# A change to a kernel

A Trainium2 kernel in raw Bass. Each change is traced through the code before it is run; then its result is given, and at the end why.

## The inputs

From the reference program:

~~~python
kernel_name = 'mk_xattn_ffn_d1_seqx_r2_0e7031'
~~~

The reference program's inputs, by name, type and shape:

~~~text
x: float32 [16, 256, 512]
ctx_1024: float32 [16, 256, 512]
L0_xattn_wq: float32 [512, 512]
L0_xattn_wk: float32 [512, 512]
L0_xattn_wv: float32 [512, 512]
L0_xattn_wo_w: float32 [512, 512]
L0_xattn_wo_b: float32 [512]
L0_ffn_W_in: float32 [512, 2048]
L0_ffn_b_in: float32 [2048]
L0_ffn_W_out: float32 [2048, 512]
L0_ffn_b_out: float32 [512]
~~~

## The kernel

This version passes the check below. Parts that the changes do not touch are left out, as marked.

~~~python
from contextlib import ExitStack
import numpy as np
import concourse.bass as bass
from concourse import mybir
ACT = mybir.ActivationFunctionType
ALU = mybir.AluOpType
AX_X = mybir.AxisListType.X
F32 = mybir.dt.float32
F32R = mybir.dt.float32r
BF16 = mybir.dt.bfloat16
F16 = mybir.dt.float16
I32 = mybir.dt.int32
ABSMAX = bass.bass_isa.ReduceOp.absmax
P = 128
NB, S, D = 16, 256, 512
H, DK = 16, 32
FF = 2048
TOK = NB * S
KC = D // P
NC4 = H // KC
WINDOW = 128
# ... lines 22 to 28 stand in the diff
SUB = TT // P
KEPT = 2
SPILT = NT - KEPT
# ... lines 32 to 41 stand in the diff
LN1_STATS = 5
def folded(a, axis):
    return np.concatenate(np.split(a, 2, axis)[:1] + [np.flip(np.split(a, 2, axis)[1], axis)], axis)
def constants():
    half = D // 2
    inv = (1.0 / np.float32(10000.0) ** (np.arange(half, dtype=np.float32) / np.float32(half))).astype(np.float32)
    ang = np.arange(S, dtype=np.float32)[None, :] * inv[:, None]
    cos, sin = folded(np.cos(ang).astype(np.float32), 1), folded(np.sin(ang).astype(np.float32), 1)
# ... lines 50 to 65 stand in the diff
    ctx_cols = ctx_d.rearrange("(c p) t -> p c t", p=P)
    x1_d = nc.dram_tensor("x1_scratch", [TOK, D], F32, kind="Internal").ap()
# ... lines 68 to 74 stand in the diff
    with ExitStack() as ctx:
        def sem(name):
            return ctx.enter_context(nc.semaphore(name))
        def sb(name, shape, dt=F32, where=ctx):
            return where.enter_context(nc.sbuf_tensor(name, shape, dt))
        win_int = sb("win_int", [P, KC, FF], BF16)
        ident = sb("ident", [P, P])
# ... lines 82 to 90 left out
        pa = ExitStack()
        w_hi, w_lo = {}, {}
# ... lines 93 to 95 left out
        rope = sb("rope", [P, 2, 2, S], F32, pa)
        mask = sb("mask", [P, 3 * P], F32, pa)
        sel = sb("sel", [P, H], F32, pa)
        wo_b = sb("wo_b", [P, D], F32, pa)
        q_st = sb("q_st", [P, H, S], F32R, pa)
        k_st = sb("k_st", [P, H, S], F32R, pa)
        part_hi = {n: sb(n + "_hi", [P, KC, S], F32R, pa) for n in ("q", "k")}
        part_lo = {n: sb(n + "_lo", [P, KC, S], F32R, pa) for n in ("q", "k")}
        v_sb = sb("v_sb", [P, 2, 2, H, DK], F32, pa)
        probs = sb("probs", [P, SLOTS, 2, S], F32, pa)
        t_hi = sb("t_hi", [P, KC, S], F32R, pa)
        t_lo = sb("t_lo", [P, KC, S], F32R, pa)
        ctx_raw = sb("ctx_raw", [P, KC, S], F32, pa)
# ... lines 109 to 125 stand in the diff
        rstd = sb("rstd", [P, 2], F32, pa)
        nt_t = sb("nt_t", [P, 2], F32, pa)
        nmr = sb("nmr", [P, 2], F32, pa)
        veps2 = roped[:, 0, 0:2 * NB]
        nt_t2 = roped[:, 1, 0:2 * NB]
        dmax = sb("dmax", [P, 2 * NB], F32, pa)
        w_s = sb("w_s", [P, 4], F32, pa)
# ... lines 133 to 155 left out
        bank = [ctx.enter_context(nc.psum_tensor(f"bank{i}", [P, 512], F32)) for i in range(8)]
        ring = bank[0:2]
        third = [bank[i] for i in (0, 1, 6, 0, 1, 6, 0, 1, 0, 1, 2, 0, 1, 2, 0, 1)]
        before = [max([m for m in range(n) if third[m] is third[n]], default=None) for n in range(H)]
        kv_bank = bank[2:4]
# ... lines 161 to 169 stand in the diff
        ctx_in, xln_in, xres_in, win_in, x1_out = (sem(n) for n in ("ctx_in", "xln_in", "xres_in", "win_in", "x1_out"))
        ln1_chain, ln1_root, ln1_norm = sem("ln1_chain"), sem("ln1_root"), sem("ln1_norm")
        ln2_chain, y2_done, dmax_done = sem("ln2_chain"), sem("y2_done"), sem("dmax_done")
        ln2_first, ln2_end = sem("ln2_first"), sem("ln2_end")
        xt_mm, xt_hi, xt_lo = sem("xt_mm"), sem("xt_hi"), sem("xt_lo")
        ot_hi, ot_lo = sem("ot_hi"), sem("ot_lo")
        c_hi, c_lo = sem("c_hi"), sem("c_lo")
        v_mm, o_mm, v_done = sem("v_mm"), sem("o_mm"), sem("v_done")
        qk_mm = {n: sem(n + "_mm") for n in ("q", "k")}
        rope_step = {n: sem(f"rope_{n}_step") for n in ("q", "k")}
        hi_done = {n: sem(n + "_hi_done") for n in ("q", "k")}
# ... lines 181 to 190 stand in the diff
        passed, idle_done = sem("passed"), sem("idle_done")
        b_in_sem = [sem(f"xq_in{i}") for i in range(2)]
        wo_raw_in = [sem(f"wo_raw_in{i}") for i in range(2)]
        bset, bset_pool = sem("bset"), sem("bset_pool")
        z_done, z_round, z_magic, z_magic_act, qt_mm, qt_hi, qt_lo = (
            sem(n) for n in ("z_done", "z_round", "z_magic", "z_magic_act", "qt_mm", "qt_hi", "qt_lo"))
        h_mm, gelu_done, hmax_done = sem("h_mm"), sem("gelu_done"), sem("hmax_done")
        h_out = [sem(f"h_out{i}") for i in range(4)]
        wo_chain, man_done = sem("wo_chain"), sem("man_done")
        cset, cset_pool = sem("cset"), sem("cset_pool")
        h_in = [sem(f"h_in{i}") for i in range(LOADS)]
        xc_in = [sem(f"xc_in{i}") for i in range(2)]
        xc_b = sem("xc_b")
        hint_done, g_done, ghi_done, glo_done, y_mm, y_done = (
            sem(n) for n in ("hint_done", "g_done", "ghi_done", "glo_done", "y_mm", "y_done"))
        y_out = [sem(f"y_out{i}") for i in range(2)]
        ROPE_OPS = 6
        WQ_OPS = 7
        WO_OPS = 8
        AHEAD = 2
# ... lines 211 to 216 stand in the diff
            step(0, 0, False, False, True, True)
            step(1, 1, False, True, True, True)
            for b in range(2, NB - 2):
# ... lines 220 to 222 left out
        def wait(e, s, value):
            if isinstance(value, int) and value <= 0:
                return
            e.wait_ge(s, value)
        def chain(e, s, base, separate=False):
            n = [0]
            def link(ins):
                n[0] += 1
                ins.then_inc(s, 1)
                e.wait_ge(s, base + n[0])
                if separate:
                    apart(e)
            link.count = n
            return link
# ... lines 237 to 239 left out
        def rsqrt(dve, link, v, r, tmp, rounds=3):
# ... lines 241 to 248 left out
        weight_stage = {"wk": v_flat.rearrange("p (c e) -> p c e", c=KC),
# ... lines 250 to 254 left out
        def _(sp):
# ... lines 256 to 272 left out
            def stack_group(n, j, i):
                rows = slice(DK * i, DK * (i + 1))
# ... lines 275 to 278 left out
                for r, part in enumerate({"k": (part_hi, part_lo, part_hi), "q": (part_hi, part_hi, part_lo)}[n]):
                    sp.dma_start(STACKS[n][DK * r:DK * (r + 1), KC * i:KC * (i + 1)].bitcast(F32),
                                 part[n][rows].bitcast(F32)).then_inc(stacked[n][i], 16)
            def stack_max(b):
                sp.wait_ge(mT_done, MAX_COPIES * b + 1)
                for i in range(1, NC4):
                    sp.dma_start(q_st[MROW:P, KC * i:KC * (i + 1)].bitcast(F32),
                                 q_st[MROW:P, 0:1].bitcast(F32).to_broadcast([P - MROW, KC, S])).then_inc(max_stacked[i - 1], 16)
            def load_xq(n, par):
                wait(sp, qt_mm, n - 1)
# ... lines 289 to 291 left out
            sp.dma_start(ident[:], t["c_ident"]).then_inc(ident_in, 16)
            sp.dma_start(sel[:], t["c_sel"]).then_inc(ident_in, 16)
            sp.dma_start(weight_stage["wk"][:, :, 0:S], wsrc["wk"][:, :, 0:S]).then_inc(wk_in[0], 16)
            load_ctx(0)
            sp.dma_start(weight_stage["wk"][:, :, S:D], wsrc["wk"][:, :, S:D]).then_inc(wk_in[1], 16)
            sp.dma_start(weight_stage["wq"], wsrc["wq"]).then_inc(w_in["wq"], 16)
# ... lines 298 to 304 stand in the diff
            load_ctx(1)
            load_win(0)
            sp.wait_ge(w_lo_done, 3)
            sp.dma_start(weight_stage["wo"], wsrc["wo"]).then_inc(w_in["wo"], 16)
            def stack_part(n, i, r, part):
                sp.dma_start(STACKS[n][DK * r:DK * (r + 1), KC * i:KC * (i + 1)].bitcast(F32),
                             part[n][DK * i:DK * (i + 1)].bitcast(F32)).then_inc(stacked[n][i], 16)
# ... lines 312 to 324 left out
                stack_part("q", i, 2, part_lo)
            for i in range(2, NC4):
                stack_part("q", i, 0, part_hi)
# ... lines 328 to 334 stand in the diff
                if has_xt:
                    load_xln(b + 2)
                stack_max(b)
                if has_proj:
# ... lines 339 to 421 left out
        def _(pe):
# ... lines 423 to 427 left out
            def x_transposes(j, s):
# ... lines 429 to 436 left out
                for c in range(KC):
                    mm = pe.transpose(x_bank[s][:, c * P:(c + 1) * P], x_ln[:, s, c * P:(c + 1) * P], ident[:])
                mm.then_inc(xt_mm, 1)
            def v_tile(j, s, chunks=range(KC)):
# ... lines 441 to 446 left out
                for c in chunks:
                    tok = slice(s * P, (s + 1) * P)
                    mm = split3(pv_bank[s][:], (cT_hi[:, c, tok], cT_lo[:, c, tok]),
                                (w_hi["wv"][:, c], w_lo["wv"][:, c]), c == 0, c == KC - 1)
                if chunks[-1] == KC - 1:
                    mm.then_inc(v_mm, 1)
            def qk_tile(j, which, half, cols=(0, 1)):
# ... lines 454 to 456 left out
                elif which == "k":
# ... lines 458 to 460 left out
                    wait(pe, res_done, 2 * (j - 2) + half - 1)
                    if half == 0:
                        wait(pe, exp_done, H * (j - 1) - 2)
                    if j == 1:
                        pe.wait_ge(rope_step["k"], ROPE_OPS)
# ... lines 466 to 473 stand in the diff
                    e = slice((2 * half + a) * P, (2 * half + a + 1) * P)
                    for c in range(KC):
                        mm = split3(dst[:, a * S:(a + 1) * S], (w_hi[w][:, c, e], w_lo[w][:, c, e]),
                                    (src[0][:, c], src[1][:, c]), c == 0, c == KC - 1)
                if cols[-1] == 1:
                    mm.then_inc(qk_mm[which], 1)
            def o_products(j, has_proj):
                for s in range(2):
                    tok = slice(s * P, (s + 1) * P)
                    pe.wait_ge(ot_hi, 2 * j + s + 1)
                    if s == 0:
                        pe.wait_ge(w_lo_done, 5)
                    if has_proj:
                        pe.wait_ge(rope_step["k"], ROPE_OPS * (j + 3))
# ... lines 488 to 494 left out
                    for c in range(KC):
                        mm = pe.matmul(kv_bank[s][:], t_lo[:, c, tok], w_hi["wo"][:, c], start=False, stop=c == KC - 1)
                        if c == KC - 1:
                            mm.then_inc(o_mm, 1)
                        yield
            def scores(b, n):
                if n % KC == 0:
                    for name in ("k", "q"):
                        pe.wait_ge(stacked[name][n // KC], STAGED * (b + 1))
# ... lines 504 to 522 stand in the diff
                    pe.wait_ge(mT_done, MAX_COPIES * b + n // 2 + 1)
# ... lines 524 to 575 stand in the diff
                    pe.wait_ge(rope_step["q"], ROPE_OPS * (b + 2))
                else:
                    pe.wait_ge(wt_done, b)
                dst = q_bank[0][:].bitcast(BF16)
                for c in range(KC):
                    mm = pe.transpose(dst[:, c * P:(c + 1) * P], w_q[:, c * P:(c + 1) * P], ident_b[:])
                mm.then_inc(wt_mm, 1)
# ... lines 583 to 588 left out
            pe.wait_ge(ident_in, 32)
            pe.wait_ge(const_done, CONSTS)
            pe.wait_ge(w_lo_done, 1)
# ... lines 592 to 608 left out
            def step(b, par, has_c, has_o, has_proj, has_xt):
                tiles = [[] for _ in range(H)]
                heavy = o_products(b - 1, has_proj) if has_o else iter(())
                def some(count):
                    for _ in range(count):
                        next(heavy, None)
# ... lines 615 to 624 left out
                    tiles[15] += [lambda: v_tile(b + 1, 1, range(3, KC))]
                tiles[14] += [lambda: some(0)]
                for n in range(H):
# ... lines 628 to 637 stand in the diff
                        clump(b, par, n // KC - 1, has_proj)
                assert next(heavy, "none") == "none"
# ... lines 640 to 654 stand in the diff
                pe.wait_ge(res_done, 2 * j)
                for s in range(2):
                    tok = slice(s * P, (s + 1) * P)
                    pe.wait_ge(ot_hi, 2 * j + s + 1)
                    for c in range(KC):
                        for w in (w_hi, w_lo):
                            pe.matmul(kv_bank[s][:], t_hi[:, c, tok], w["wo"][:, c], start=c == 0 and w is w_hi, stop=False)
                    pe.wait_ge(ot_lo, 2 * j + s + 1)
# ... lines 663 to 675 stand in the diff
                mm.then_inc(qt_mm, 1)
            first_tile()
            pe.wait_ge(res_done, 2 * NB)
# ... lines 679 to 681 left out
            def q_transposes(n, par):
                for u in range(SUB):
                    pe.wait_ge(z_round, SUB * n + u + 1 - SUB)
                    if u == 0:
                        wait(pe, qt_lo, KC * n)
                        wait(pe, qt_hi, KC * n)
                    for c in range(KC):
                        mm = pe.transpose(bank[4 + c][:, u * P:(u + 1) * P], xq[:, par, u, c * P:(c + 1) * P], ident[:])
                mm.then_inc(qt_mm, 1)
            def hidden_chunk(n, par, f):
                wait(pe, gelu_done, FC * n + f - 3)
                for c in range(KC):
                    if f == 0:
                        pe.wait_ge(qt_lo, KC * n + c + 1)
                    for part in (qT_hi, qT_lo):
                        mm = pe.matmul(bank[f % 4][:], win_int[:, c, f * P:(f + 1) * P], part[:, par, c],
                                       start=c == 0 and part is qT_hi, stop=c == KC - 1 and part is qT_lo)
                mm.then_inc(h_mm, 1)
            def first_chunks():
# ... lines 701 to 704 left out
                for f in range(4):
                    for c in range(KC):
                        if f == 0:
                            pe.wait_ge(qt_lo, c + 1)
                        mm = pe.matmul(bank[f][:], win_int[:, c, f * P:(f + 1) * P], qT_lo[:, 0, c], start=False, stop=c == KC - 1)
# ... lines 710 to 726 left out
            def tile_c(i, par, opening=False, closing=False):
# ... lines 728 to 734 left out
                for f in range(FC - 4 if closing else FC):
                    if opening and f == 0:
# ... lines 737 to 740 left out
                        for u in range(SUB):
                            mm = product(f, u, g_lo)
                    else:
                        both(f)
                        for u in range(SUB):
                            product(f, u, g_hi)
                            mm = product(f, u, g_lo)
                    mm.then_inc(y_mm, 1)
                if closing:
                    for group, chunks in (((0, 1), range(FC - 4, FC - 1)), ((0, 1), range(FC - 1, FC)), ((2, 3), range(FC - 4, FC))):
                        for u in group:
                            for f in chunks:
# ... lines 753 to 755 left out
                                mm = product(f, u, g_lo)
# ... lines 757 to 766 left out
        def _(act):
            def split_hi(which, j, src=roped):
                act.wait_ge(rope_step[which], ROPE_OPS * (j + 1))
                for i in range(NC4):
                    wait(act, stacked[which][i], STAGED * j)
                act.copy(part_hi[which][:], src[:]).then_inc(hi_done[which], 1)
            def ctx_hi(j):
                act.wait_ge(ctx_in, 16 * (j + 1))
                wait(act, v_mm, 2 * j)
                act.copy(cT_hi[:], ctx_raw[:]).then_inc(c_hi, 1)
            def root1(j):
                act.wait_ge(ln1_chain, LN1_OPS * j + LN1_STATS)
                act.activation(nt_t[:], veps[:], ACT.Ln).then_inc(ln1_root, 1)
                act.wait_ge(ln1_root, 2 * j + 1)
                act.activation(rstd[:], nt_t[:], ACT.Exp, scale=-0.5).then_inc(ln1_root, 1)
            def norm1(j):
                act.wait_ge(ln1_chain, LN1_OPS * (j + 1))
                for s in range(2):
                    act.activation(x_ln[:, s], x_ln[:, s], ACT.Identity, bias=nmr[:, s:s + 1],
                                   scale=rstd[:, s:s + 1]).then_inc(ln1_norm, 1)
            def lead(src, s, done):
                act.copy(t_hi[:, :, s * P:(s + 1) * P], src[s][:].rearrange("p (c t) -> p c t", c=KC)).then_inc(done, 1)
            def xt_lead(j, s):
                act.wait_ge(xt_mm, 2 * j + s + 1)
                lead(x_bank, s, xt_hi)
            def oT_copy(j, half):
                act.wait_ge(pv_mm, NC4 * j + 2 * (half + 1))
                if half == 0:
# ... lines 795 to 801 stand in the diff
                act.copy(t_hi[:, :, tok], oT[:, :, tok]).then_inc(ot_hi, 1)
            def v_copy(j, par, s):
                act.wait_ge(v_mm, 2 * j + s + 1)
                act.copy(v_sb[:, par, s], pv_bank[s][:].rearrange("p (h d) -> p h d", h=H)).then_inc(v_done, 1)
            def centre(j, s):
                act.wait_ge(ln2_chain, LN2_OPS * j + 3 * s + 2)
                if s == 0:
                    wait(act, dmax_done, 2 * j - 1)
                act.activation(rt[:, s].rearrange("p c t -> p (c t)"), x_res[:, s], ACT.Identity, bias=mv[:, 1, s, 0:1], scale=-1.0).then_inc(y2_done, 1)
# ... lines 811 to 835 stand in the diff
            def wk_hi(half):
                act.wait_ge(wk_in[half], 16)
                e = slice(half * S, (half + 1) * S)
                act.copy(w_hi["wk"][:, :, e], weight_stage["wk"][:, :, e]).then_inc(w_hi_done, 1)
            act.preload_act_table_set("natural_log_exp_and_others")
            root1(0)
            wk_hi(0)
# ... lines 843 to 849 stand in the diff
            act.wait_ge(ident_in, 32)
            act.copy(k_st[MROW:P], sel[MROW:P].rearrange("p (h o) -> p h o", o=1).to_broadcast([P - MROW, H, S])).then_inc(sel_done, 1)
            split_hi("k", 0, oT)
            weight_hi("wo")
            split_hi("q", 0)
            v_copy(0, 0, 0)
            v_copy(0, 0, 1)
            ctx_hi(1)
            root1(1)
# ... lines 859 to 884 stand in the diff
                        root1(b + 2)
                    if n in (8, 9, 10, 11) and not has_proj:
                        first_tile(n - 8)
                oT_copy(b, 0)
                if has_o:
# ... lines 890 to 893 left out
                act.copy(win_int[:, :, bass.ds(b * P, P)],
                         q_bank[0][:].bitcast(BF16)[:, 0:D].rearrange("p (c f) -> p c f", c=KC)).then_inc(wt_done, 1)
# ... lines 896 to 904 left out
            def scale_tile(n, par):
                act.wait_ge(b_in_sem[par], 8 * n + (16 if par == 0 else 8))
                for u in range(SUB):
                    col = bass.ds(SUB * n + u, 1)
                    act.activation(xq[:, par, u], xq[:, par, u], ACT.Identity, bias=x_b[:, col],
                                   scale=x_a[:, col]).then_inc(z_done, 1)
# ... lines 911 to 914 left out
            def tile_b(n, par, spilt, more):
                for f in range(FC):
# ... lines 917 to 927 left out
                    act.activation(dst, bank[f % 4][:], ACT.Gelu, bias=b_in[:, f:f + 1],
                                   scale=g_scale[:, f:f + 1]).then_inc(gelu_done, 1)
# ... lines 930 to 981 left out
        def _(dve):
# ... lines 983 to 1018 left out
            def first_tile():
                link = chain(dve, ln2_first, 0)
                for _ in ln2_scales(link, slice(0, SUB)):
                    pass
                assert link.count[0] == FIRST_OPS
            def residual(j, s):
                dve.wait_ge(o_mm, 2 * j + s + 1)
# ... lines 1026 to 1044 stand in the diff
                cos, sin = rope[:, 0], rope[:, 1]
                s = rope_step[which]
                if half == 0:
                    dve.wait_ge(qk_mm[which], 2 * (j + 1))
                    if which == "k":
                        wait(dve, lo_done["q"], KC * j)
                        wait(dve, dmax_done, 2 * (j - 2))
                    elif not first:
                        dve.wait_ge(lo_done["k"], KC * (j + 1))
                dve.tensor_tensor(rt[:, 0], a, (cos, sin)[half], ALU.mult).then_inc(s, 1)
                dve.tensor_tensor(rt[:, 1], b, (sin, cos)[half], ALU.mult).then_inc(s, 1)
                dve.wait_ge(s, base + 2)
                dve.tensor_tensor(dst[:, 2 * half:2 * half + 2], rt[:, 0], rt[:, 1],
                                  (ALU.subtract, ALU.add)[half]).then_inc(s, 1)
                dve.wait_ge(s, base + 3)
            def rest(src, s, lead, count, done):
                dve.wait_ge(lead, count)
                tok = slice(s * P, (s + 1) * P)
                dve.tensor_tensor(t_lo[:, :, tok], src[s][:].rearrange("p (c t) -> p c t", c=KC),
# ... lines 1064 to 1077 stand in the diff
                link(dve.tensor_reduce(w_s[:, 0:1], w_raw[:], AX_X, ALU.max, apply_absolute_value=True))
                link(dve.tensor_scalar(w_s[:, 1:2], w_s[:, 0:1], QMIN, None, ALU.max))
                link(dve.reciprocal(w_s[:, 2:3], w_s[:, 1:2]))
                link(dve.tensor_scalar(w_s[:, 3:4], w_s[:, 2:3], 127.0, None, ALU.mult))
                link(dve.tensor_scalar(w_raw[:], w_raw[:], w_s[:, 3:4], MAGIC, ALU.mult, ALU.add))
                wait(dve, wt_mm, b)
                link(dve.tensor_scalar(w_q[:], w_raw[:], MAGIC, None, ALU.subtract))
                link(dve.tensor_copy(win_amax[:, bass.ds(b, 1)], w_s[:, 1:2]))
                assert link.count[0] == WQ_OPS
# ... lines 1087 to 1097 stand in the diff
            def ctx_rest(c):
                if c == 0:
                    dve.wait_ge(c_hi, 1)
                dve.tensor_tensor(cT_lo[:, c], ctx_raw[:, c], cT_hi[:, c].bitcast(F32), ALU.subtract).then_inc(c_lo, 1)
            def wk_rest(half):
                dve.wait_ge(w_hi_done, half + 1)
                e = slice(half * S, (half + 1) * S)
                dve.tensor_tensor(w_lo["wk"][:, :, e], weight_stage["wk"][:, :, e], w_hi["wk"][:, :, e].bitcast(F32),
                                  ALU.subtract).then_inc(w_lo_done, 1)
            def q_rest(c):
                if c == 0:
                    dve.wait_ge(hi_done["q"], 1)
                dve.tensor_tensor(part_lo["q"][:, c], roped[:, c], part_hi["q"][:, c].bitcast(F32), ALU.subtract).then_inc(lo_done["q"], 1)
            wk_rest(0)
# ... lines 1112 to 1118 stand in the diff
            rotate(0, "k", 0, oT, True)
            rotate(0, "k", 1, oT, True)
            weight_lo(3, "wv")
# ... lines 1122 to 1125 left out
            dve.wait_ge(c_in, 16 * TABLES)
            ln1_stats(1)
            ln1_finish(1)
# ... lines 1129 to 1147 stand in the diff
                    rotate(b + 1, "q", 0)
                    rotate(b + 1, "q", 1)
                if has_o:
                    residual(b - 1, 0)
                    ln2_moments(b - 1, 0)
                if has_xt:
# ... lines 1154 to 1157 left out
                if has_o:
# ... lines 1159 to 1161 left out
                    largest(b - 1, 1)
            steps(dve, step)
            def ot_rest(j, s):
# ... lines 1165 to 1179 stand in the diff
            ln2_moments(NB - 1, 0)
            largest(NB - 1, 0)
            residual(NB - 1, 1)
            ln2_moments(NB - 1, 1)
            link = chain(dve, ln2_end, 0)
            for _ in ln2_scales(link, slice(SUB, 2 * NB)):
# ... lines 1186 to 1217 left out
            def quantise_wout(j, par):
                link = chain(dve, wo_chain, WO_OPS * j)
                col = bass.ds(j, 1)
# ... lines 1221 to 1306 left out
        def _(pool):
# ... lines 1308 to 1312 left out
            def ctx_lo(j, quarter):
                c = quarter
                if quarter == 0:
                    pool.wait_ge(c_hi, j + 1)
                pool.tensor_tensor(cT_lo[:, c], ctx_raw[:, c], cT_hi[:, c].bitcast(F32), ALU.subtract).then_inc(c_lo, 1)
            def ot_rest(j, s):
                pool.wait_ge(ot_hi, 2 * j + s + 1)
                tok = slice(s * P, (s + 1) * P)
                pool.tensor_tensor(t_lo[:, :, tok], oT[:, :, tok], t_hi[:, :, tok].bitcast(F32), ALU.subtract).then_inc(ot_lo, 1)
            def bias_x(j):
                pool.wait_ge(xres_in, 16 * (j + 1))
                for s in range(2):
                    pool.tensor_tensor(x_res[:, s], x_res[:, s], wo_b[:], ALU.add).then_inc(xres_b, 1)
            def band(b, n):
                pool.wait_ge(exp_done, H * b + n + 1)
# ... lines 1328 to 1333 left out
            for c in range(KC):
                ctx_lo(1, c)
            def step(b, par, has_c, has_o, has_proj, has_xt):
                if has_proj:
                    for c in range(KC):
                        split_lo("k", b + 1, c)
                if has_o:
# ... lines 1341 to 1355 stand in the diff
            pool.drain().then_inc(a_done, 1)
            pool.wait_ge(a_done, 4)
            pool.wait_ge(bset, 1)
# ... lines 1359 to 1361 left out
            pool.wait_ge(b_out_in, 16)
            def bias_tile(i, par):
                pool.wait_ge(xc_in[par], 8 * i + (16 if par == 0 else 8))
                for u in range(SUB):
                    pool.wait_ge(hint_done, FC * i + 6 + 2 * u)
                    pool.tensor_tensor(xq[:, par, u], xq[:, par, u], b_out[:], ALU.add).then_inc(xc_b, 1)
# ... lines 1368 to 1394 left out
~~~

## The check

Each version is built for the chip and then run in the instruction-level simulator with its race detector on. The run must end, and the outputs must be finite and agree with the reference within bounds. A version can fail by a data race, a semaphore race, a deadlock, NaN or inf, wrong values, a read of memory that it has not written, or a refusal by the build. The simulator fills memory that was never written with NaN and refuses most reads of bytes that still belong to an earlier tile.

## Change 1, to the kernel above

~~~diff
--- before.py
+++ after.py
@@ -22,7 +22,6 @@
 STACK = P // DK
 MROW = 3 * DK
 SLOTS = 8
-HOT = DK + NC4 - 1
 FC = FF // P
 TT = 512
 NT = TOK // TT
@@ -32,10 +31,10 @@
 EPS = 1e-5
 SCORE_SCALE = float(np.sqrt(DK))
 CONSTS = 3
-TABLES = 4
+TABLES = 3
 QMIN = 1e-8
 MAGIC = 1.5 * 2.0 ** 23
-NEG = float(np.finfo(np.float32).min)
+FAR = float(np.finfo(np.float32).max)
 LOADS = 8
 RSQRT_SEED = float(0x5F3759DF)
 LN1_OPS = 9
@@ -50,16 +49,13 @@
     lay = lambda a: np.ascontiguousarray(a.reshape(2, P, S).transpose(1, 0, 2).reshape(P, 2 * S).astype(np.float32))
     rope = np.stack([lay(cos), lay(sin)], 1)
     q, k = np.arange(S)[:, None], np.arange(S)[None, :]
-    mask = folded(folded(np.where(np.abs(q - k) <= WINDOW, 0.0, NEG).astype(np.float32), 0), 1)
+    mask = folded(folded(np.where(np.abs(q - k) <= WINDOW, 0.0, FAR).astype(np.float32), 0), 1)
     assert not mask[:P, :P].any() and not mask[P:, P:].any()
     mask = np.concatenate([mask[P:], mask[:P, P:]], 1)
-    hot = np.tile((np.arange(HOT) % NC4 == NC4 - 1).astype(np.float32), (P, 1))
-    row, col = np.arange(P)[:, None], np.arange(P)[None, :]
-    pick = np.stack([row == DK * (col // DK) + i for i in range(NC4)], 1).astype(np.float32)
     sel = np.zeros((P, H), np.float32)
     for h in range(H):
         sel[MROW + h, h] = sel[MROW + H + h, h] = 1.0
-    return {"c_rope": rope, "c_mask": mask, "c_sel": sel, "c_hot": hot, "c_pick": pick, "c_ident": np.eye(P, dtype=np.float32)}
+    return {"c_rope": rope, "c_mask": mask, "c_sel": sel, "c_ident": np.eye(P, dtype=np.float32)}
 def build(nc, t):
     x_d, ctx_d, out_d = t["x"], t["ctxT"], t["out"]
     x_rows = x_d.rearrange("(n s p) d -> n p s d", p=P, s=2)
@@ -68,7 +64,6 @@
     x1_rows = x1_d.rearrange("(n s p) d -> n p s d", p=P, s=2)
     x1_tiles = x1_d.rearrange("(n u p) d -> n p u d", p=P, u=SUB)
     out_tiles = out_d.rearrange("(n u p) d -> n p u d", p=P, u=SUB)
-    den_d = nc.dram_tensor("den_scratch", [P // NC4, NC4 * S], F32, kind="Internal").ap()
     hid_d = nc.dram_tensor("hidden_scratch", [SPILT * FC, P, TT], F32, kind="Internal").ap()
     win_rows = t["winT"].rearrange("(j p) d -> j p d", p=P)
     wout_rows = t["wout"].rearrange("(j p) d -> j p d", p=P)
@@ -109,17 +104,18 @@
         cT_hi = sb("cT_hi", [P, KC, S], F32R, pa)
         cT_lo = sb("cT_lo", [P, KC, S], F32R, pa)
         oT = sb("oT", [P, NC4, S], F32, pa)
-        hot = sb("hot", [P, HOT], F32, pa)
-        pick = sb("pick", [P, NC4, P], F32, pa)
         x_ln = sb("x_ln", [P, 2, D], F32, pa)
         x_res = sb("x_res", [P, 2, D], F32, pa)
         rt = sb("rt", [P, 2, 2, S], F32, pa)
         roped = sb("roped", [P, KC, S], F32, pa)
         w_raw = sb("w_raw", [P, D], F32, pa)
         w_q = sb("w_q", [P, D], BF16, pa)
-        row_max = sb("row_max", [P, 2, H], F32, pa)
-        neg_max = sb("neg_max", [P, 2, P], F32, pa)
-        den_r = neg_max[:].rearrange("p a q -> p (a q)")
+        row_min = sb("row_min", [P, 2, H], F32, pa)
+        row_sum = sb("row_sum", [P, 2, H], F32, pa)
+        lse = sb("lse", [P, 2, H], F32, pa)
+        lse_e = sb("lse_e", [P, 2, H], F32, pa)
+        lse_t = sb("lse_t", [P, 2, H], F32, pa)
+        shift = sb("shift", [P, 2, P], F32, pa)
         bn = sb("bn", [P, 2, 2, 6], F32, pa)
         mv = sb("mv", [P, 2, 2, 2], F32, pa)
         veps = sb("veps", [P, 2], F32, pa)
@@ -161,9 +157,7 @@
         q_bank = bank[4:6]
         pv_bank = bank[6:8]
         x_bank = [bank[4], bank[6]]
-        den_bank = q_bank[1]
-        share = probs[:, 0:2].rearrange("p n k q -> p (n k q)")
-        c_in, rope_in, ident_in, pick_in, b_out_in = (sem(n) for n in ("c_in", "rope_in", "ident_in", "pick_in", "b_out_in"))
+        c_in, rope_in, ident_in, b_out_in = (sem(n) for n in ("c_in", "rope_in", "ident_in", "b_out_in"))
         w_in = {n: sem("in_" + n) for n in ("wk", "wq", "wv", "wo")}
         wk_in = [w_in["wk"], sem("in_wk_second")]
         w_hi_done, w_lo_done, const_done, sel_done = sem("w_hi_done"), sem("w_lo_done"), sem("const_done"), sem("sel_done")
@@ -181,10 +175,10 @@
         lo_done = {n: sem(n + "_lo_done") for n in ("q", "k")}
         stacked = {n: [sem(f"{n}_stacked{i}") for i in range(NC4)] for n in ("q", "k")}
         max_stacked = [sem(f"max_stacked{i}") for i in range(1, NC4)]
-        s_mm, max_done, msplit, mT_mm, mT_done = (sem(n) for n in ("s_mm", "max_done", "msplit", "mT_mm", "mT_done"))
+        s_mm, min_done, sum_done, log_done, lse_chain, mT_mm, mT_done = (
+            sem(n) for n in ("s_mm", "min_done", "sum_done", "log_done", "lse_chain", "mT_mm", "mT_done"))
         st_mm, exp_done, p_ready, pv_mm = sem("st_mm"), sem("exp_done"), sem("p_ready"), sem("pv_mm")
-        den_mm, den_done, den_out, share_in, share_mm, oT_out, onorm = (
-            sem(n) for n in ("den_mm", "den_done", "den_out", "share_in", "share_mm", "oT_out", "onorm"))
+        oT_out = sem("oT_out")
         xres_b, res_done = sem("xres_b"), sem("res_done")
         wq_chain, wt_mm, wt_done = sem("wq_chain"), sem("wt_mm"), sem("wt_done")
         a_done = sem("a_done")
@@ -211,6 +205,7 @@
         LN2_OPS = 6
         FIRST_OPS = 13
         MAX_COPIES = 2
+        LSE_OPS = 5
         STAGED = 16 * (STACK - 1)
         STACKS = {"k": k_st, "q": q_st}
         def steps(e, step):
@@ -298,7 +293,6 @@
             sp.dma_start(rope[:].rearrange("p a b s -> p a (b s)"), t["c_rope"]).then_inc(rope_in, 16)
             sp.dma_start(weight_stage["wv"], wsrc["wv"]).then_inc(w_in["wv"], 16)
             sp.dma_start(mask[:], t["c_mask"]).then_inc(c_in, 16)
-            sp.dma_start(hot[:], t["c_hot"]).then_inc(c_in, 16)
             sp.dma_start(wo_b[:], t["wo_b"]).then_inc(c_in, 16)
             sp.dma_start(b_in[:], t["b_in"]).then_inc(c_in, 16)
             load_xln(1)
@@ -328,7 +322,6 @@
                 stack_part("q", i, 1, part_hi)
                 stack_part("q", i, 2, part_lo)
             load_ctx(2)
-            sp.dma_start(pick[:], t["c_pick"]).then_inc(pick_in, 16)
             def step(b, has_o, has_proj, has_xt, has_next):
                 if has_o:
                     load_xres(b - 1)
@@ -466,8 +459,6 @@
                 elif half == 0:
                     pe.wait_ge(xt_hi, 2 * j + 2)
                     pe.wait_ge(xt_lo, 2 * j + 2)
-                else:
-                    wait(pe, den_done, j - 1)
                 dst = (kv_bank if which == "k" else q_bank)[half]
                 w = "w" + which
                 for a in cols:
@@ -504,19 +495,19 @@
                 if n < 2:
                     wait(pe, exp_done, H * b)
                 else:
-                    pe.wait_ge(max_done, 2 * (H * b + n - 1))
+                    pe.wait_ge(sum_done, 2 * (H * b + n - 1))
                 for qb in range(2):
                     mm = pe.matmul(ring[n % 2][:, qb * S:(qb + 1) * S], q_st[0:MROW, n, qb * P:(qb + 1) * P],
                                    k_st[0:MROW, n], start=True, stop=True)
                 mm.then_inc(s_mm, 1)
             def max_transposes(b, has_proj):
-                pe.wait_ge(msplit, 2 * (b + 1))
+                pe.wait_ge(lse_chain, LSE_OPS * (b + 1))
                 if has_proj:
-                    pe.wait_ge(v_done, 2 * (b + 2))
+                    pe.wait_ge(v_done, 2 * (b + 2) - 1)
                 else:
-                    pe.wait_ge(oT_out, 2 * b)
+                    pe.wait_ge(oT_out, 2 * b - 1)
                 for qb in range(2):
-                    mm = pe.transpose(pv_bank[1][:, qb * P:(qb + 1) * P], neg_max[:, qb], ident[:])
+                    mm = pe.transpose(pv_bank[0][:, qb * P:(qb + 1) * P], shift[:, qb], ident[:])
                 mm.then_inc(mT_mm, 1)
             def scores_t(b, n, has_o, has_proj):
                 if n in (0, 2):
@@ -524,52 +515,37 @@
                 elif n % KC == 0:
                     pe.wait_ge(max_stacked[n // KC - 1], 16 * (b + 1))
                 if n < 2:
-                    pe.wait_ge(max_done, 2 * H * (b + 1))
+                    pe.wait_ge(sum_done, 2 * H * (b + 1))
                 elif n == 10 and has_o:
                     pe.wait_ge(res_done, 2 * (b - 1) + 1)
                 elif n == 10:
                     pe.wait_ge(rope_step["k"], ROPE_OPS * (b + 2))
-                elif n == 2 and has_proj:
-                    pe.wait_ge(v_done, 2 * (b + 2) - 1)
-                elif n == 2:
-                    pe.wait_ge(oT_out, 2 * b - 1)
                 if before[n] is not None:
                     pe.wait_ge(exp_done, H * b + before[n] + 1)
                 for kb in range(2):
                     mm = pe.matmul(third[n][:, kb * S:(kb + 1) * S], k_st[:, n, kb * P:(kb + 1) * P],
                                    q_st[:, n], start=True, stop=True)
                 mm.then_inc(st_mm, 1)
-            def weighted(b, par, i, kb):
+            def weighted(b, par, i, kb, has_proj):
                 if kb == 0:
                     pe.wait_ge(p_ready, H * b + KC * (i + 1))
                     if i == 0:
                         pe.wait_ge(v_done, 2 * (b + 1))
                         pe.wait_ge(exp_done, H * b + 6)
                     elif i == 2:
-                        pe.wait_ge(mT_done, MAX_COPIES * (b + 1))
+                        if has_proj:
+                            pe.wait_ge(v_done, 2 * (b + 2))
+                        else:
+                            pe.wait_ge(oT_out, 2 * b)
                 for c in range(KC):
                     n = KC * i + c
                     mm = pe.matmul(pv_bank[i // 2][DK * c:DK * (c + 1), (i % 2) * S:(i % 2 + 1) * S],
                                    v_sb[:, par, kb, n], probs[:, n % SLOTS, kb], start=kb == 0, stop=kb == 1)
                 if kb == 1:
                     mm.then_inc(pv_mm, 1)
-            def denominators(b, i, kb, has_proj):
-                if i == 0 and kb == 0:
-                    wait(pe, den_done, b)
-                    if has_proj:
-                        pe.wait_ge(rope_step["q"], ROPE_OPS * (b + 2))
-                one_hot = hot[:, NC4 - 1 - i:NC4 - 1 - i + DK]
-                for c in range(KC):
-                    n = KC * i + c
-                    mm = pe.matmul(den_bank[DK * c:DK * (c + 1), 0:S], one_hot, probs[:, n % SLOTS, kb],
-                                   start=i == 0 and kb == 0, stop=i == NC4 - 1 and kb == 1)
-                if kb == 1:
-                    mm.then_inc(den_mm, 1)
             def clump(b, par, i, has_proj):
                 for kb in range(2):
-                    weighted(b, par, i, kb)
-                for kb in range(2):
-                    denominators(b, i, kb, has_proj)
+                    weighted(b, par, i, kb, has_proj)
             def w_transposes(b, has_proj):
                 pe.wait_ge(wq_chain, WQ_OPS * (b + 1))
                 if has_proj:
@@ -628,10 +604,10 @@
                     scores(b, n)
                     for tile in tiles[n]:
                         tile()
-                some(7)
+                some(12)
                 max_transposes(b, has_proj)
                 some(4)
-                for n, count in enumerate((1, 2, 2, 2, 1, 1, 1, 0, 1, 1, 0, 0, 1, 0, 0, 0)):
+                for n, count in enumerate((1, 1, 1, 1, 1, 0, 1, 0, 1, 0, 0, 0, 1, 0, 0, 0)):
                     scores_t(b, n, has_o, has_proj)
                     some(count)
                     if n in (7, 11, 15):
@@ -640,15 +616,6 @@
                 w_transposes(b, has_proj)
                 clump(b, par, NC4 - 1, has_proj)
             steps(pe, step)
-            def last_shares():
-                pe.wait_ge(pick_in, 16)
-                pe.wait_ge(exp_done, H * NB)
-                for s in range(2):
-                    pe.wait_ge(den_done, NB + s)
-                    for i in range(NC4):
-                        mm = pe.matmul(ring[s][:, i * P:(i + 1) * P], pick[:, i], den_r[:, s * P:(s + 1) * P],
-                                       start=True, stop=True)
-                    mm.then_inc(share_mm, 1)
             def last_products():
                 j = NB - 1
                 pe.wait_ge(w_lo_done, 5)
@@ -663,13 +630,11 @@
                     for c in range(KC):
                         mm = pe.matmul(kv_bank[s][:], t_lo[:, c, tok], w_hi["wo"][:, c], start=False, stop=c == KC - 1)
                     mm.then_inc(o_mm, 1)
-            last_shares()
             last_products()
             def first_tile():
                 pe.wait_ge(z_done, SUB)
                 pe.wait_ge(wt_done, NB)
                 pe.wait_ge(oT_out, 2 * NB)
-                pe.wait_ge(den_done, NB + 1)
                 for u in range(SUB):
                     for c in range(KC):
                         mm = pe.transpose(bank[4 + c][:, u * P:(u + 1) * P], xq[:, 0, u, c * P:(c + 1) * P], ident[:])
@@ -795,7 +760,9 @@
                     wait(act, ot_lo, 2 * j)
                 act.copy(oT[:, 2 * half:2 * half + 2].rearrange("p i t -> p (i t)"), pv_bank[half][:]).then_inc(oT_out, 1)
             def ot_lead(j, s, has_q):
-                act.wait_ge(onorm, 2 * (j + 1) if j < NB - 1 else 2 * j + s + 1)
+                act.wait_ge(oT_out, 2 * (j + 1))
+                if s == 0:
+                    wait(act, o_mm, 2 * j)
                 if s == 0 and has_q:
                     act.wait_ge(qk_mm["q"], 2 * (j + 3))
                 tok = slice(s * P, (s + 1) * P)
@@ -811,25 +778,34 @@
             def max_copy(b, i, c=slice(0, KC)):
                 act.wait_ge(mT_mm, b + 1)
                 act.copy(q_st[MROW:P, KC * i + c.start:KC * i + c.stop, :],
-                         pv_bank[1][MROW:P, 0:S].rearrange("p (o t) -> p o t", o=1).to_broadcast([P - MROW, c.stop - c.start, S])).then_inc(mT_done, 1)
+                         pv_bank[0][MROW:P, 0:S].rearrange("p (o t) -> p o t", o=1).to_broadcast([P - MROW, c.stop - c.start, S])).then_inc(mT_done, 1)
             def softmax_exp(b, n):
                 act.wait_ge(st_mm, H * b + n + 1)
                 if n % KC == 0:
-                    wait(act, den_mm, NC4 * b + n // KC - 1)
+                    wait(act, pv_mm, NC4 * b + n // KC - 1)
                 act.activation(probs[:, n % SLOTS].rearrange("p k q -> p (k q)"), third[n][:], ACT.Exp,
-                               scale=SCORE_SCALE).then_inc(exp_done, 1)
+                               scale=-1.0).then_inc(exp_done, 1)
             def first_tile(u):
                 act.wait_ge(b_in_sem[0], 16)
                 act.wait_ge(ln2_first, FIRST_OPS)
                 act.activation(xq[:, 0, u], xq[:, 0, u], ACT.Identity, bias=ln2_b[:, u:u + 1],
                                scale=ln2_r[:, u:u + 1]).then_inc(z_done, 1)
-            def store_sums(j):
-                act.wait_ge(den_done, j + 1)
-                act.dma_start(den_d.rearrange("m (i s) -> (m i) s", s=S), den_r).then_inc(den_out, 16)
-            def spread_shares(j):
-                act.wait_ge(den_out, 16 * (j + 1))
-                rows = den_d.rearrange("m (o e) -> m o e", o=1).to_broadcast([P // NC4, NC4, NC4 * S])
-                act.dma_start(share, rows).then_inc(share_in, 16)
+            def row_sums(b, n):
+                if n == 0:
+                    wait(act, lse_chain, LSE_OPS * b)
+                for qb in range(2):
+                    act.wait_ge(min_done, 2 * (H * b + n) + qb + 1)
+                    sc = ring[n % 2][:, qb * S:(qb + 1) * S]
+                    act.activation(sc, sc, ACT.Exp, scale=-1.0, bias=row_min[:, qb, n:n + 1],
+                                   accum_out=row_sum[:, qb, n:n + 1]).then_inc(sum_done, 1)
+            def logs(b):
+                act.wait_ge(sum_done, 2 * H * (b + 1))
+                act.activation(lse[:], row_sum[:], ACT.Ln).then_inc(log_done, 1)
+                act.wait_ge(log_done, 2 * b + 1)
+                act.activation(lse_e[:], lse[:], ACT.Exp, scale=-1.0).then_inc(log_done, 1)
+            def wq_scaled():
+                act.wait_ge(w_in["wq"], 16)
+                act.activation(w_hi["wq"][:], weight_stage["wq"], ACT.Copy, scale=-SCORE_SCALE).then_inc(w_hi_done, 1)
             def weight_hi(n):
                 act.wait_ge(w_in[n], 16)
                 act.copy(w_hi[n][:], weight_stage[n]).then_inc(w_hi_done, 1)
@@ -843,7 +819,7 @@
             ctx_hi(0)
             norm1(0)
             wk_hi(1)
-            weight_hi("wq")
+            wq_scaled()
             xt_lead(0, 0)
             xt_lead(0, 1)
             weight_hi("wv")
@@ -859,26 +835,27 @@
             def step(b, par, has_c, has_o, has_proj, has_xt):
                 if has_proj:
                     norm1(b + 1)
-                if has_proj:
-                    xt_lead(b + 1, 0)
-                    xt_lead(b + 1, 1)
-                if has_o:
-                    store_sums(b - 1)
-                    spread_shares(b - 1)
-                if has_proj:
-                    v_copy(b + 1, 1 - par, 0)
-                    split_hi("k", b + 1)
-                if has_o:
-                    ot_lead(b - 1, 0, has_proj)
-                    ot_lead(b - 1, 1, has_proj)
+                for n in range(H):
+                    row_sums(b, n)
+                    if n == 3 and has_proj:
+                        xt_lead(b + 1, 0)
+                        xt_lead(b + 1, 1)
+                    if n == 8 and has_proj:
+                        v_copy(b + 1, 1 - par, 0)
+                    if n == 9 and has_proj:
+                        split_hi("k", b + 1)
+                    if n == 12 and has_o:
+                        ot_lead(b - 1, 0, has_proj)
+                        ot_lead(b - 1, 1, has_proj)
+                logs(b)
                 if has_proj:
                     v_copy(b + 1, 1 - par, 1)
-                if has_xt:
-                    ctx_hi(b + 2)
                 max_copy(b, 0, slice(0, 2))
                 max_copy(b, 0, slice(2, KC))
                 for n in range(H):
                     softmax_exp(b, n)
+                    if n == 4 and has_xt:
+                        ctx_hi(b + 2)
                     if n == 6 and has_proj:
                         split_hi("q", b + 1)
                     if n == 10 and has_xt:
@@ -1026,19 +1003,24 @@
                 if s == 0:
                     dve.wait_ge(xres_b, 2 * (j + 1))
                 dve.tensor_tensor(x_res[:, s], kv_bank[s][:], x_res[:, s], ALU.add).then_inc(res_done, 1)
-            def row_maxima(b, n):
+            def row_minima(b, n):
                 dve.wait_ge(s_mm, H * b + n + 1)
                 apart(dve)
                 for qb in range(2):
                     sc = ring[n % 2][:, qb * S:(qb + 1) * S]
-                    dve.tensor_tensor_reduce(sc, sc, mask[:, (1 - qb) * P:(1 - qb) * P + S], 1.0, NEG, ALU.add, ALU.max,
-                                             row_max[:, qb, n:n + 1]).then_inc(max_done, 1)
-            def split_max(b):
-                dve.wait_ge(max_done, 2 * H * (b + 1))
-                dve.tensor_scalar(neg_max[:, :, MROW:MROW + H].bitcast(F32R), row_max[:], -1.0, None, ALU.mult).then_inc(msplit, 1)
-                dve.wait_ge(msplit, 2 * b + 1)
-                dve.scalar_tensor_tensor(out=neg_max[:, :, MROW + H:P].bitcast(F32R), in0=row_max[:], scalar=-1.0,
-                                         in1=neg_max[:, :, MROW:MROW + H], op0=ALU.mult, op1=ALU.subtract).then_inc(msplit, 1)
+                    dve.tensor_tensor_reduce(sc, sc, mask[:, (1 - qb) * P:(1 - qb) * P + S], 1.0, FAR, ALU.add, ALU.min,
+                                             row_min[:, qb, n:n + 1]).then_inc(min_done, 1)
+            def log_sums(b):
+                hi, lo = shift[:, :, MROW:MROW + H], shift[:, :, MROW + H:P]
+                link = chain(dve, lse_chain, LSE_OPS * b)
+                dve.wait_ge(log_done, 2 * b + 1)
+                link(dve.tensor_tensor(lse[:], lse[:], row_min[:], ALU.subtract))
+                dve.wait_ge(log_done, 2 * b + 2)
+                link(dve.tensor_tensor(lse_t[:], row_sum[:], lse_e[:], ALU.mult))
+                link(dve.scalar_tensor_tensor(out=lse[:], in0=lse_t[:], scalar=-1.0, in1=lse[:], op0=ALU.add, op1=ALU.add))
+                link(dve.tensor_copy(hi.bitcast(F32R), lse[:]))
+                link(dve.tensor_tensor(lo.bitcast(F32R), lse[:], hi, ALU.subtract))
+                assert link.count[0] == LSE_OPS
             def rotate(j, which, half, dst=roped, first=False):
                 base = ROPE_OPS * j + 3 * half
                 a, b = (z[:].rearrange("p (c s) -> p c s", c=2) for z in (q_bank if which == "q" else kv_bank))
@@ -1064,14 +1046,6 @@
                                   t_hi[:, :, tok].bitcast(F32), ALU.subtract).then_inc(done, 1)
             def xt_rest(j, s):
                 rest(x_bank, s, xt_hi, 2 * j + s + 1, xt_lo)
-            def invert(b):
-                dve.wait_ge(den_mm, NC4 * (b + 1))
-                dve.reciprocal(den_r, den_bank[:, 0:S]).then_inc(den_done, 1)
-            def normalise(b, half):
-                dve.wait_ge(oT_out, 2 * b + half + 1)
-                dve.wait_ge(share_in, 16 * (b + 1))
-                part = oT[:, 2 * half:2 * half + 2].rearrange("p i t -> p (i t)")
-                dve.tensor_tensor(part, part, share[:, 2 * half * S:2 * (half + 1) * S], ALU.mult).then_inc(onorm, 1)
             def quantise_win(b):
                 dve.wait_ge(win_in, 16 * (b + 1))
                 link = chain(dve, wq_chain, WQ_OPS * b)
@@ -1087,11 +1061,15 @@
             dve.memset(idle_b, 0.0).then_inc(idle_done, 1)
             ln1_stats(0)
             ln1_finish(0)
-            dve.memset(neg_max[:], 0.0).then_inc(const_done, 1)
+            dve.memset(shift[:], 0.0).then_inc(const_done, 1)
             dve.memset(magic_c[:], MAGIC).then_inc(const_done, 1)
             dve.wait_ge(ident_in, 32)
             dve.tensor_copy(ident_b[:], ident[:]).then_inc(const_done, 1)
             dve.wait_ge(const_done, CONSTS)
+            def wq_rest():
+                dve.wait_ge(w_hi_done, 3)
+                dve.scalar_tensor_tensor(out=w_lo["wq"][:], in0=weight_stage["wq"], scalar=-SCORE_SCALE, in1=w_hi["wq"][:].bitcast(F32),
+                                         op0=ALU.mult, op1=ALU.subtract).then_inc(w_lo_done, 1)
             def weight_lo(i, n):
                 dve.wait_ge(w_hi_done, i + 1)
                 dve.tensor_tensor(w_lo[n][:], weight_stage[n], w_hi[n][:].bitcast(F32), ALU.subtract).then_inc(w_lo_done, 1)
@@ -1112,7 +1090,7 @@
             for c in range(KC):
                 ctx_rest(c)
             wk_rest(1)
-            weight_lo(2, "wq")
+            wq_rest()
             xt_rest(0, 0)
             xt_rest(0, 1)
             dve.wait_ge(rope_in, 16)
@@ -1129,19 +1107,16 @@
             weight_lo(4, "wo")
             def step(b, par, has_c, has_o, has_proj, has_xt):
                 between = {p: [] for p in range(H // 2)}
-                if has_o:
-                    between[0] += [lambda: invert(b - 1)]
-                    between[4] += [lambda: normalise(b - 1, 0), lambda: normalise(b - 1, 1)]
                 if has_proj:
                     between[1] += [lambda: xt_rest(b + 1, 0), lambda: xt_rest(b + 1, 1)]
                     between[2] += [lambda: rotate(b + 1, "k", 0)]
                     between[3] += [lambda: rotate(b + 1, "k", 1)]
                 for n in range(H):
-                    row_maxima(b, n)
+                    row_minima(b, n)
                     if n % 2:
                         for work in between[n // 2]:
                             work()
-                split_max(b)
+                log_sums(b)
                 if not has_proj:
                     first_tile()
                 if has_proj:
@@ -1165,15 +1140,6 @@
                 dve.wait_ge(ot_hi, 2 * j + s + 1)
                 tok = slice(s * P, (s + 1) * P)
                 dve.tensor_tensor(t_lo[:, :, tok], oT[:, :, tok], t_hi[:, :, tok].bitcast(F32), ALU.subtract).then_inc(ot_lo, 1)
-            dve.wait_ge(den_mm, NC4 * NB)
-            for s in range(2):
-                tok = slice(s * P, (s + 1) * P)
-                dve.reciprocal(den_r[:, tok], den_bank[:, tok]).then_inc(den_done, 1)
-            dve.wait_ge(oT_out, 2 * NB)
-            for s in range(2):
-                tok = slice(s * P, (s + 1) * P)
-                dve.wait_ge(share_mm, s + 1)
-                dve.tensor_tensor(oT[:, :, tok], oT[:, :, tok], ring[s][:].rearrange("p (i t) -> p i t", i=NC4), ALU.mult).then_inc(onorm, 1)
             ot_rest(NB - 1, 0)
             ot_rest(NB - 1, 1)
             residual(NB - 1, 0)
@@ -1341,15 +1307,12 @@
                     ot_rest(b - 1, 0)
                     ot_rest(b - 1, 1)
                     bias_x(b - 1)
-                if has_xt:
-                    ctx_lo(b + 2, 0)
-                    ctx_lo(b + 2, 1)
                 for n in range(H):
                     band(b, n)
                     if 6 <= n < 10 and has_proj:
                         split_lo("q", b + 1, n - 6)
-                    if n in (1, 3) and has_xt:
-                        ctx_lo(b + 2, n // 2 + 2)
+                    if 10 <= n < 14 and has_xt:
+                        ctx_lo(b + 2, n - 10)
             steps(pool, step)
             pool.wait_ge(ot_lo, 2 * NB)
             bias_x(NB - 1)
~~~

### Trace

1. The hunks, in order.
- Constants: `HOT` goes, `TABLES` becomes 3, and `NEG` becomes `FAR`, the positive float maximum in the mask. The hot and pick tables and `den_d` go.
- SBUF: `hot`, `pick`, `row_max` and `neg_max` go. `row_min`, `row_sum`, `lse`, `lse_e`, `lse_t` (each [P, 2, 16]) and `shift` come.
- Semaphores: the `den_*`, `share_*`, `onorm`, `max_done`, `msplit` and `pick_in` names go. `min_done`, `sum_done`, `log_done` and `lse_chain` come, with `LSE_OPS = 5`.
- SP: the hot and pick loads go.
- PE: `scores` waits on `sum_done`. The transposes move to `pv_bank[0]`, `denominators` and `last_shares` go, and the wait in `weighted` changes.
- ACT: `row_sums`, `logs` and `wq_scaled` come. `max_copy` reads `pv_bank[0]`, Exp has scale -1, and `step` is reordered.
- DVE: `row_minima`, `log_sums` and `wq_rest` replace the maxima, the split and the normalising.
- Pool: `ctx_lo` moves to n = 10..13.

2. Is the arithmetic sound? The query weight is scaled by `-SCORE_SCALE`, in both its high and low parts, so a score is -s. Adding `FAR` at masked places and taking `ALU.min` gives row_min = -max. Then `ACT.Exp, scale=-1.0, bias=row_min` gives exp(s - max), with a masked place at exp of about -3.4e38, which is 0. `log_sums` forms ln(sum) - row_min plus the correction sum*exp(-ln sum) - 1, which is L = max + ln(sum). It splits L into `hi` and `lo`, and the transposed score becomes -s + L, so Exp at scale -1 gives s - L. The probabilities come out normalised, which accounts for the removed denominators.

3. Table count: the printed `c_in` loads are now mask, wo_b and b_in, three increments of 16, and DVE waits `16 * TABLES` = 48. That agrees. `const_done` still gets three increments, with `shift` in the place of `neg_max`.

4. Ring slots: does PE overwrite a ring bank too early? `scores(b, n)` writes `ring[n % 2]` after `sum_done >= 2*(16b + n - 1)`. For n = 2, b = 0 that is 2, the two Exp passes of n = 0. For n = 15 it is 28, which covers heads 0..13. Head n - 2 is always finished, and for n < 2 `exp_done >= H*b` covers the previous step. This closes.

5. Bank 6 with the transposes: `max_transposes` waits `v_done >= 2*(b+2) - 1`, which is the first v tile out of `pv_bank[0]`, or `oT_out >= 2b - 1` without projection. `scores_t` at n = 2 writes bank 6, and waits `mT_done >= 2b + 2`, both copies. `weighted` i = 0 waits `exp_done >= 16b + 6`, head 5, the last user of bank 6 among the thirds. For i = 2, `pv_bank[1]` is guarded by `v_done >= 2*(b+2)`. This holds.

6. Within a ring bank, how do DVE and ACT follow each other? DVE, for head n, issues two instructions:
`for qb in range(2): ... dve.tensor_tensor_reduce(sc, sc, mask..., row_min[:, qb, n:n + 1]).then_inc(min_done, 1)`.
ACT has `act.wait_ge(min_done, 2 * (H * b + n) + qb + 1)` and then reads and writes `sc`.
With b = 0, n = 0: ACT's qb = 0 pass needs min_done 1, which arrives when DVE ends qb = 0. DVE then goes straight to qb = 1 with no wait on ACT between. `sc` is columns 0..255 for qb = 0 and 256..511 for qb = 1 of the same `[P, 512]` F32 tensor, 2 KiB, one bank, all four quadrants. So DVE reads and writes columns 256..511 of bank 0 while ACT reads and writes columns 0..255.

7. Does disjointness in columns save that? The Trainium skill's PSUM page says that two engines on one bank and quadrant at once raise `PSUM_COLLISION`, also at disjoint columns, and that colliding reads come back wrong. Nothing orders DVE's qb = 1 against ACT's qb = 0: ACT waits for 1, DVE waits only for `s_mm`. The same holds for n = 1 on bank 1 and for every head to b = 15, n = 15. The old code had no ACT access to the ring here, so this pair is new. It is an unordered bank conflict.

8. The `lse` buffer: who holds it between the logarithm and the subtraction? ACT in `logs`:
`act.activation(lse[:], row_sum[:], ACT.Ln).then_inc(log_done, 1)`, then `act.wait_ge(log_done, 2 * b + 1)`, then `act.activation(lse_e[:], lse[:], ACT.Exp, scale=-1.0)`.
DVE in `log_sums`: `dve.wait_ge(log_done, 2 * b + 1)` and then `dve.tensor_tensor(lse[:], lse[:], row_min[:], ALU.subtract)`.
At b = 0 both engines are released by log_done = 1. ACT reads `lse` while DVE writes it in place. The wait for 2b + 2 comes only after the subtraction. No other semaphore joins them, so this is a write against a read that nothing orders, in every step. If DVE lands first, `lse_e` becomes exp(row_min - ln sum) and the correction is wrong.

9. Remaining places. `row_sum` is rewritten by ACT in step b + 1 only after `wait(act, lse_chain, LSE_OPS * b)` for that step, so DVE's read is closed. `probs` slots reuse after `pv_mm >= 4b + n//4 - 1`: at n = 8 that is 4b + 1, group 0 consumed, which fits eight slots. For `t_hi`, ACT's added `wait(act, o_mm, 2 * j)` covers the products of the previous batch. Reordering ACT around xt_lead and v_copy depends on PE's tile order, partly on lines left out, so no deadlock can be read from the printed lines. The operands are plain for their engines: ACT and DVE may read and write fp32 PSUM.

10. Weighing: the build shows no refusal in the printed lines, and the values are right in intent. Two unordered pairs stand: DVE's second half against ACT's first half in one PSUM bank, met at the very first head, and `lse` written by DVE while ACT's Exp reads it, met in the first step. Both are missing orders on every schedule, so the race detector is expected to stop the run before any output comparison. The forecast is a data race.

Verdict before the run: it fails with a data race (chance of passing: 4 in 100).

### Result

The version failed with a data race.

~~~text
PsumBankConflict: PSUM bank conflict (core 0): Activation READ(bank0) and the earlier DVE WRITE(bank0) both use PSUM bank 0, partitions 0-31, and nothing orders them: the earlier instruction is DVE instruction #52 and engine Activation is only synchronized with DVE instructions through #51.
Prior Instruction I-12849 : DVE TENSOR_TENSOR_REDUCE_ADD_MIN out=[dt.float32@bank0_set+256:[[512, 128], [1, 256]], dt.float32@row_min_set+16:[[32, 128], [1, 1]]] in=[dt.float32@bank0_set+256:[[512, 128], [1, 256]], dt.float32@mask_set:[[384, 128], [1, 256]], 340282346638528860000000000000000000000, 1] isa_opcode=174 verify=True op_name=TENSOR_TENSOR_REDUCE_ADD_MIN rd1_en=True subdim=0 shape=CustomDveShape.TTSS imm2=0.0 row=1 perf_max=0 stateful=False 
Current Instruction I-9237 : ACT Activation wait:S[min_done]>=1 out=[dt.float32@bank0_set:[[512, 128], [1, 256]], dt.float32@row_sum_set:[[32, 128], [1, 1]]] in=[dt.float32@bank0_set:[[512, 128], [1, 256]], dt.float32@row_min_set:[[32, 128], [1, 1]], -1, 0] func=ActivationFunctionType.Exp  update:S[sum_done]++1
~~~

## Trying a fix

Steps 6 and 7 found this: DVE #52 is the `qb = 1` reduction at bank0+256, while `min_done>=1` covers DVE only through #51. ACT must wait for both halves. Step 8's `lse` race is mended too: DVE must wait for both logarithm steps.

~~~diff
--- before.py
+++ after.py
@@ -795,5 +795,5 @@
                     wait(act, lse_chain, LSE_OPS * b)
                 for qb in range(2):
-                    act.wait_ge(min_done, 2 * (H * b + n) + qb + 1)
+                    act.wait_ge(min_done, 2 * (H * b + n) + 2)
                     sc = ring[n % 2][:, qb * S:(qb + 1) * S]
                     act.activation(sc, sc, ACT.Exp, scale=-1.0, bias=row_min[:, qb, n:n + 1],
@@ -1014,7 +1014,6 @@
                 hi, lo = shift[:, :, MROW:MROW + H], shift[:, :, MROW + H:P]
                 link = chain(dve, lse_chain, LSE_OPS * b)
-                dve.wait_ge(log_done, 2 * b + 1)
+                dve.wait_ge(log_done, 2 * b + 2)
                 link(dve.tensor_tensor(lse[:], lse[:], row_min[:], ALU.subtract))
-                dve.wait_ge(log_done, 2 * b + 2)
                 link(dve.tensor_tensor(lse_t[:], row_sum[:], lse_e[:], ALU.mult))
                 link(dve.scalar_tensor_tensor(out=lse[:], in0=lse_t[:], scalar=-1.0, in1=lse[:], op0=ALU.add, op1=ALU.add))
~~~

ACT now enters a ring bank after both DVE halves, and PE refills it only after both ACT passes. DVE changes `lse` after ACT's Exp has read it. Both DVE halves need only `s_mm`, and `logs` needs nothing from `log_sums` of its step, so neither wait closes a cycle. The reordered ACT work against left-out PE tiles, and bank reuse guarded there, remain the risk; passing is more likely than not. Chance of passing: 77 in 100.

The patched version passed the check.

The run confirms that both waits together pass, and that the reordered ACT work does not deadlock in the simulator; the patched version was not run on a chip. The patch cures the bank conflict. It gives up the overlap of ACT's first half with DVE's second, and of the `lse` subtraction with ACT's second logarithm step. The `log_done` hunk was not tested alone, so only the code supports it.

## Why change 1 failed

The rule that decides the case is in the Trainium skill's PSUM page: order accesses of different engines by bank and quadrant, not by address. Before the change only PE and DVE used the ring in the score loop. `s_mm` put DVE behind PE, and `max_done` put PE's refill behind DVE.

The second fault, in `lse`, follows the plain rule for a shared buffer: an in-place write must wait for every other engine's read of the old value. No run reported it. There was no `lse` before the change.

A chip would be harmed by the bank conflict: that page measured VectorE against ScalarE on one bank and quadrant at disjoint columns raising `PSUM_COLLISION`, with wrong reads and mostly dropped writes. This kernel on a chip was not run.

The trace in hindsight. The forecast was right. Steps 6 and 7 decided it, with the exact pair at head 0.

Step 8's second fault is real in the printed code, but the message does not reach it. The patched version does not have it, because DVE's subtraction now waits for `log_done` at 2b + 2. Step 9 left the ACT and PE order open because of left-out lines. The patched version keeps that ACT order, so its pass settles the deadlock doubt for the simulator.

To carry over. When a second engine starts to read or write PSUM that another engine uses in several instructions, check that every pair of their accesses to one bank and quadrant is ordered, whatever the columns. A count released after one of those instructions does not cover the next one, which may be in flight.
